# A change to a kernel

A Trainium2 kernel in raw Bass. Each change is traced through the code before it is run; then its result is given, and at the end why.

## The inputs

From the reference program:

~~~python
kernel_name = 'mk_adj_ffn_d1_adj_r2_bff4db'
_drawn_inputs = setup_inputs
def setup_inputs(seed: int=0):
    np.random.seed(seed)
    _w = jnp.asarray
    def _rec_inputs():
        import jax
        import jax.numpy as jnp
        _gk = jax.random.key(seed)
        x = -0.0002928 + 1 * jax.random.normal(jax.random.fold_in(_gk, 1), (64, 128, 128), jnp.float32)
        _w = (1.0 + jnp.arange(128, dtype=jnp.float32)) ** (-0.5)
        _w = _w / _w.mean()
        _pij = jnp.clip(0.03125 * _w[:, None] * _w[None, :], 0.0, 1.0)
        _a = jax.random.uniform(jax.random.fold_in(_gk, 2), (64, 128, 128)) < _pij
        adj = _a.astype(jnp.int32)
        return (x, adj)
    x, adj = _rec_inputs()
    def _L0_gnn_setup():
        import jax, jax.numpy as jnp
        import numpy as np
        ALPHA = 0.2
        NEG_BIG = -9000000000000000.0
        key = jax.random.key(seed)
        k1, k2, k3, k4 = jax.random.split(key, 4)
        B, N, Fin, Fout = (8, 1024, 128, 128)
        h = jax.random.normal(k1, (B, N, Fin), dtype=jnp.float32)
        adj = jax.random.randint(k2, (B, N, N), 0, 2, dtype=jnp.int32)
        gain = 1.414
        limW = gain * np.sqrt(6.0 / (Fin + Fout))
        W = jax.random.uniform(k3, (Fin, Fout), dtype=jnp.float32, minval=-limW, maxval=limW)
        lima = gain * np.sqrt(6.0 / (2 * Fout + 1))
        a = jax.random.uniform(k4, (2 * Fout, 1), dtype=jnp.float32, minval=-lima, maxval=lima)
        return {'h': h, 'adj': adj, 'W': W, 'a': a}
    _L0_gnn_all = _L0_gnn_setup()
    _L0_gnn_in = {k: v for k, v in _L0_gnn_all.items() if k in ('W', 'a')}
    del _L0_gnn_all
    def _L0_ffn_setup():
        import jax, jax.numpy as jnp
        import numpy as np
        D_MODEL = 128
        N_EXPERTS = 16
        HIDDEN = 256
        SCALE = 0.02
        key = jax.random.key(seed)
        ks = jax.random.split(key, 5)
        x = jax.random.normal(ks[0], (4, 4096, D_MODEL), dtype=jnp.float32)
        gate_w = jax.random.normal(ks[1], (D_MODEL, N_EXPERTS), dtype=jnp.float32) * SCALE
        gate_b = jnp.zeros((N_EXPERTS,), dtype=jnp.float32)
        w1 = jax.random.normal(ks[2], (N_EXPERTS, D_MODEL, HIDDEN), dtype=jnp.float32) * SCALE
        w2 = jax.random.normal(ks[3], (N_EXPERTS, D_MODEL, HIDDEN), dtype=jnp.float32) * SCALE
        w3 = jax.random.normal(ks[4], (N_EXPERTS, HIDDEN, D_MODEL), dtype=jnp.float32) * SCALE
        return {'x': x, 'gate_w': gate_w, 'gate_b': gate_b, 'w1': w1, 'w2': w2, 'w3': w3}
    _L0_ffn_all = _L0_ffn_setup()
    _L0_ffn_in = {k: v for k, v in _L0_ffn_all.items() if k in ('gate_w', 'gate_b', 'w1', 'w2', 'w3')}
    del _L0_ffn_all
    return {'x': x, 'adj': adj, 'L0_gnn_W': _L0_gnn_in['W'], 'L0_gnn_a': _L0_gnn_in['a'], 'L0_ffn_gate_w': _L0_ffn_in['gate_w'], 'L0_ffn_gate_b': _L0_ffn_in['gate_b'], 'L0_ffn_w1': _L0_ffn_in['w1'], 'L0_ffn_w2': _L0_ffn_in['w2'], 'L0_ffn_w3': _L0_ffn_in['w3']}
def setup_inputs(seed=0):
    import zlib
    import numpy as np
    out = dict(_drawn_inputs(seed))
    spreads = {'L0_ffn_gate_b': (0.0, 0.8)}
    factors = {'L0_ffn_gate_w': 8.0, 'L0_ffn_w1': 8.0, 'L0_ffn_w2': 8.0, 'L0_ffn_w3': 8.0}
    for name, (base, spread) in spreads.items():
        noise = np.random.default_rng([zlib.crc32(name.encode()), seed]).standard_normal(out[name].shape)
        drawn = base * np.exp(spread * noise) if base else spread * noise
        out[name] = jnp.asarray(drawn.astype(out[name].dtype))
    for name, factor in factors.items():
        out[name] = (out[name] * factor).astype(out[name].dtype)
    return out
~~~

## The kernel

This version passes the check below. Parts that the changes do not touch are left out, as marked.

~~~python
from contextlib import ExitStack
import concourse.bass as bass
from concourse import mybir
F32 = mybir.dt.float32
F32R = mybir.dt.float32r
F16 = mybir.dt.float16
BF16 = mybir.dt.bfloat16
I32 = mybir.dt.int32
U32 = mybir.dt.uint32
ALU = mybir.AluOpType
ACT = mybir.ActivationFunctionType
AX_X = mybir.AxisListType.X
P = 128
# ... lines 14 to 16 left out
def gnn_moe_kernel(nc, x, adj, gnn_w, gnn_a, gate_w, gate_b, w1, w2, w3, out):
    B, N, D = x.shape
    E, _, H = w1.shape
    assert N == P and D == P and H == 2 * P and E == 16
    Q = 4
    GROUPS = B // Q
    TOKENS = B * N
# ... lines 24 to 36 stand in the diff
            return ctx.enter_context(nc.sbuf_tensor(name, shape, dt))
        def sem(name):
            return ctx.enter_context(nc.semaphore(name))
        bank = [ctx.enter_context(nc.psum_tensor(f"bank{i}", [P, 512], F32)) for i in range(8)]
        hT_ps, z_ps, wh_ps, pT_ps, o_ps, h2T_ps, logit_ps, rank_ps = bank
        xT_ps, mlp_ps, gT_ps, y_ps = bank[0:2], bank[2:4], bank[4:6], bank[6:8]
        x_all = sb("x_all", [P, B * D], F32)
# ... lines 44 to 46 left out
        w3s = sb("w3s", [P, E * 2 * D], F32)
        ident = sb("ident", [P, P], F32)
        ident_b = sb("ident_b", [P, P], BF16)
        before = sb("before", [P, P], F16)
# ... lines 51 to 60 stand in the diff
        a_col = sb("a_col", [P, 2], F32)
        a_rep = sb("a_rep", [P, 2, P], F32)
# ... lines 63 to 65 left out
        adj_s = sb("adj_s", [P, 2, Q * N], I32)
        mask = sb("mask", [P, 2, Q * N], BF16)
# ... lines 68 to 80 left out
        neg_e = sb("neg_e", [P, Q * N], F32)
        neg_max = sb("neg_max", [P, 2, Q], F32)
        prob = sb("prob", [P, Q * N], F32)
        row_sum = sb("row_sum", [P, 2, Q], F32)
        inv_sum = sb("inv_sum", [P, Q], F32)
        probT = sb("probT", [P, Q * N], F32)
        v1m = sb("v1m", [P, Q * D], F32)
        exp_v = sb("exp_v", [P, Q * D], F32)
        pre = sb("pre", [P, Q * D], F32)
        pay = sb("pay", [P, 2, K, Q, ROW], F32)
        h2T = sb("h2T", [P, Q * N], F32)
# ... lines 92 to 98 stand in the diff
        count = sb("count", [P, E], F16)
# ... lines 100 to 108 stand in the diff
        ntile_i = sb("ntile_i", [P, E], I32)
        ntile_f = sb("ntile_f", [P, E], F32)
# ... lines 111 to 123 stand in the diff
        silu = sb("silu", [P, 2, H], F32)
# ... lines 125 to 133 stand in the diff
        gnn_in = sem("gnn_in")
        gate_in = sem("gate_in")
        adj_in = [sem(f"adj_in{i}") for i in range(2)]
        w12_in = [sem(f"w12_in{i}") for i in range(2)]
        w3_in = sem("w3_in")
        scattered = [[sem(f"scattered{i}_{k}") for k in range(K)] for i in range(2)]
# ... lines 140 to 147 stand in the diff
        gwT_copied = sem("gwT_copied")
        a_spread = sem("a_spread")
# ... lines 150 to 170 left out
        x2_done = sem("x2_done")
        pay0_done = sem("pay0_done")
        pay1_done = sem("pay1_done")
# ... lines 174 to 192 left out
        gap_done = sem("gap_done")
        each_chosen = sem("each_chosen")
        group_n_done = sem("group_n_done")
        rank_of_done = sem("rank_of_done")
        pos_f_done = sem("pos_f_done")
# ... lines 198 to 208 stand in the diff
        mlp_done = sem("mlp_done")
        silu_done = sem("silu_done")
        hid_done = sem("hid_done")
        hidT_done = sem("hidT_done")
# ... lines 213 to 221 stand in the diff
        def wait_apart(eng, *counts):
            counts = [(s, n if isinstance(n, int) else eng.to_reg(n)) for s, n in counts]
            eng.wait_ge(pool_const, 2)
            for s, n in counts:
                wait(eng, s, n)
        def valid(n, end):
            return not isinstance(n, int) or 0 <= n < end
        def iterations(eng, body):
            for it in range(-2, 4):
                body(it, it % 2)
            with eng.Fori(0, (GROUPS - 6) // 2) as trip:
# ... lines 233 to 236 left out
        def tiles(eng, body):
# ... lines 238 to 246 left out
            for j in range(2):
                body(TILES // U, j)
        def tile_at(trip, j, ahead):
            trip, j = trip + (j + ahead) // U, (j + ahead) % U
            return trip * U + j, trip, j
        def slot_sent(g, slot):
            return 8 * Q * (g - slot)
        def cols(t, g, n=Q * D):
            return t[:, bass.ds(g * n, n)]
        def fill_up(eng, first, end):
            ends = [eng.alloc_register(f"end{e}") for e in range(first, end)]
            eng.wait_ge(end_done, 1)
            eng.reg_load(ends, end_i[0:1, first:end])
            for reg in ends:
                row = eng.snap(reg, donate=True, min_val=0, max_val=E * REGION - P)
                eng.dma_start(rows_dram[bass.ds(row, P), :], zero_rows[:, :]).then_inc(filled, 16)
        block = ctx.enter_context(nc.Block())
        @block.sync
        def _(sp):
            x_v = x.rearrange("b n f -> n b f")
            adj_v = adj.rearrange("b n m -> n b m")
            def load_x(g):
                sp.dma_start(x_all[:, g * Q * D:(g + 1) * Q * D].rearrange("p (q f) -> p q f", q=Q),
                             x_v[:, g * Q:(g + 1) * Q, :]).then_inc(x_in[sum(g >= n for n in X_STARTS[1:])], 16)
            def load_weights(e, slot):
                wait(sp, w12_lo_done, e - 1)
                for w, column in ((w1, 0), (w2, H)):
                    sp.dma_start(w12[:, slot, column:column + H],
                                 w[bass.ds(e, 1), :, :].rearrange("e d h -> (e d) h")).then_inc(w12_in[slot], 16)
                sp.dma_start(w3s[:, bass.ds(e * (2 * D), 2 * D)].rearrange("p (c d) -> p c d", c=2),
                             w3[bass.ds(e, 1), :, :].rearrange("e (c p) d -> p (e c) d", c=2)).then_inc(w3_in, 16)
            def load_adj(g, slot):
                wait(sp, mask_done, g - 1)
                sp.dma_start(adj_s[:, slot, :].rearrange("p (q m) -> p q m", q=Q),
                             adj_v[:, bass.ds(g * Q, Q), :]).then_inc(adj_in[slot], 16)
            load_x(0)
            sp.dma_start(gw[:, :], gnn_w).then_inc(gnn_in, 16)
            sp.dma_start(a_col[:, :], gnn_a.rearrange("(k f) o -> f (k o)", k=2),
                         allow_slow_non_contiguous=True).then_inc(gnn_in, 16)
            load_adj(0, 0)
            load_x(1)
            load_adj(1, 1)
            sp.dma_start(gate_ws[:, :], gate_w).then_inc(gate_in, 16)
            for q in range(Q):
# ... lines 291 to 338 stand in the diff
            nc.gpsimd.memset(ones_h[:, :], 1.0)
            nc.gpsimd.memset(before[:, :], 1.0).then_inc(pool_const, 1)
            pool.wait_ge(pool_const, 1)
            nc.gpsimd.affine_select(out=ident[:, :], in_=ident[:, :], compare_op=ALU.not_equal, fill=1.0,
                                    base=0, pattern=[[-1, P]], channel_multiplier=1)
            nc.gpsimd.affine_select(out=before[:, :], in_=before[:, :], compare_op=ALU.is_gt, fill=0.0,
# ... lines 345 to 358 stand in the diff
                            out=rows_dram, out_offset=bass.IndirectOffsetOnAxis(
                                ap=pos[:, slot, k, q:q + 1].bitcast(U32), axis=0),
                            in_=pay[:, slot, k, q, :], in_offset=None,
                        ).then_inc(scattered[slot][k], 16)
# ... lines 363 to 384 stand in the diff
            pe.wait_ge(gnn_in, 32)
            nc.tensor.transpose(hT_ps[:, 0:P], gw[:, :], ident[:, :]).then_inc(gwT_done, 1)
# ... lines 387 to 392 left out
            def body(it, s):
                g = it
                if valid(g, GROUPS):
                    pe.wait_ge(h_done, g + 1)
                    wait(pe, hT_copied, g)
# ... lines 398 to 401 left out
                if valid(g, GROUPS):
                    pe.wait_ge(pT_copied, g + 1)
                    pe.wait_ge(wh_copied, g + 1)
                    wait(pe, v_done, g)
# ... lines 406 to 410 left out
                if valid(g, GROUPS):
                    pe.wait_ge(pay0_done, g + 1)
                    wait(pe, h2T_copied, g)
# ... lines 414 to 417 left out
                if valid(g, GROUPS):
                    pe.wait_ge(hT_copied, g + 1)
                    wait(pe, e_done, g)
# ... lines 421 to 423 left out
                if valid(g, GROUPS):
                    pe.wait_ge(prob_done, g + 1)
                    wait(pe, pT_copied, g)
# ... lines 427 to 438 left out
                if valid(g, GROUPS):
# ... lines 440 to 442 left out
                    wait(pe, logit_copied, g)
# ... lines 444 to 450 left out
                if valid(g, GROUPS):
                    wait(pe, wh_copied, g)
# ... lines 453 to 457 left out
                if valid(g, GROUPS):
                    pe.wait_ge(chosen_done, g + 1)
                    wait(pe, count_done, g)
                    wait(pe, rank_of_done, g)
                    nc.tensor.matmul(rank_ps[:, 0:Q * E], before[:, :], chosen_h[:, :, :], start=True, stop=False,
                                     skip_group_check=True)
                    nc.tensor.matmul(rank_ps[:, 0:Q * E], ones_h[:, :], count[:, :].unsqueeze(1).to_broadcast([P, Q, E]),
# ... lines 465 to 468 left out
                    last.then_inc(rank_done, 1)
            iterations(pe, body)
# ... lines 471 to 480 stand in the diff
            expert_reg = [pe.alloc_register(f"expert{j}") for j in range(U)]
            expert = {}
            def load_expert(trip, j):
                pe.reg_load(expert_reg[j], table_e[j:j + 1, bass.ds(trip, 1)])
            def read_expert(j):
                expert[j] = pe.snap(expert_reg[j], min_val=0, max_val=E - 1)
            load_expert(0, 0)
            def tile(trip, j):
                n, tr, m = tile_at(trip, j, 2)
                if valid(n, TILES):
                    pe.wait_ge(rows_in[m], tr * 16 + 16)
                    nc.tensor.transpose(xT_ps[m % 2][:, 0:P], rows[:, m, 0:D], ident[:, :]).then_inc(xT_done, 1)
                n, tr, m = tile_at(trip, j, -2)
                if valid(n, TILES):
# ... lines 495 to 498 left out
                    wait(pe, y_copied, n - 1)
# ... lines 500 to 503 left out
                n, tr, m = tile_at(trip, j, -1)
# ... lines 505 to 510 left out
                n, tr, m = tile_at(trip, j, 1)
# ... lines 512 to 519 left out
                n, tr, m = tile_at(trip, j, 2)
# ... lines 521 to 524 left out
        def _(act):
            nc.scalar.preload_act_table_set("natural_log_exp_and_others")
            act.wait_ge(gwT_done, 1)
            nc.scalar.activation(gwT[:, :], hT_ps[:, 0:P], ACT.Copy).then_inc(gwT_copied, 1)
            act.wait_ge(wa_done, 1)
            nc.scalar.activation(wa_rep[:, :, :], z_ps[:, 0:2 * P], ACT.Copy).then_inc(wa_copied, 1)
            def body(it, s):
                g = it
                if valid(g, GROUPS):
                    act.wait_ge(hT_done, g + 1)
                    wait(act, wh_done, g)
                    nc.scalar.activation(hT[:, :], hT_ps[:, :], ACT.Copy).then_inc(hT_copied, 1)
                g = it - 1
                if valid(g, GROUPS):
                    act.wait_ge(e_done, g + 1)
                    wait(act, pT_done, g)
# ... lines 541 to 546 left out
                if valid(g, GROUPS):
                    act.wait_ge(v_done, g + 1)
                    wait(act, x2_done, g)
                    nc.scalar.activation(exp_v[:, :], v1m[:, :], ACT.Exp, bias=ones_e[:, 0:1]).then_inc(exp_done, 1)
                g = it - 3
                if valid(g, GROUPS):
                    act.wait_ge(h2T_done, g + 1)
                    wait(act, logit_done, g)
                    nc.scalar.activation(h2T[:, :], h2T_ps[:, :], ACT.Copy).then_inc(h2T_copied, 1)
                g = it + 1
                if valid(g, GROUPS):
                    wait_apart(act, (rstd_done, g + 1),
                               (hT_done, g))
                    for q in range(Q):
                        last = nc.scalar.activation(h[:, q * D:(q + 1) * D], x_all[:, bass.ds(g * (Q * D) + q * D, D)],
                                                    ACT.Identity, bias=shift[:, Q + q:Q + q + 1],
                                                    scale=rstd[:, Q + q:Q + q + 1])
                    last.then_inc(h_done, 1)
                g = it - 1
                if valid(g, GROUPS):
                    act.wait_ge(pT_done, g + 1)
                    wait(act, o_done, g)
                    nc.scalar.activation(probT[:, :], pT_ps[:, :], ACT.Copy).then_inc(pT_copied, 1)
                g = it
                if valid(g, GROUPS):
                    act.wait_ge(z_done, g + 1)
                    wait(act, e_done, g)
                    nc.scalar.activation(relu_z[:, :], z_ps[:, :], ACT.Relu, scale=1 / ALPHA - 1).then_inc(relu_done, 1)
                if valid(it + 2, GROUPS) or valid(it - 2, GROUPS):
# ... lines 576 to 578 left out
                    nc.scalar.activation(rs0[:, :], lnv[:, :], ACT.Exp, scale=-0.5).then_inc(rs_done, 1)
                e = it - 1
                if valid(e, E):
                    wait_apart(act, (w12_in[1 - s], (e - (1 - s)) * 16 + 32))
                    nc.scalar.activation(w12_split[:, bass.ds(e * W, 2 * H)], w12[:, 1 - s, :], ACT.Copy).then_inc(w12_hi_done, 1)
                g = it
                if valid(g, GROUPS):
# ... lines 586 to 591 stand in the diff
                    if not isinstance(g, int) or g >= 2:
                        counts += [(scattered[s][0], slot_sent(g, s))]
                    wait_apart(act, *counts)
                    for q in range(Q):
                        last = nc.scalar.activation(pay[:, s, 0, q, 0:D], x_all[:, bass.ds(g * (Q * D) + q * D, D)],
# ... lines 597 to 604 stand in the diff
                n, tr, m = tile_at(trip, j, 0)
                if valid(n, TILES):
                    act.wait_ge(mlp_done, n + 1)
                    wait(act, hid_done, n - 1)
                    nc.scalar.activation(silu[:, m % 2, :], mlp_ps[m % 2][:, 0:H], ACT.Silu).then_inc(silu_done, 1)
                n, tr, m = tile_at(trip, j, 2)
                if valid(n, TILES):
                    act.wait_ge(xT_done, n + 1)
                    wait(act, mlp_done, n - 1)
                    nc.scalar.activation(xT_hi[:, m % 2, :], xT_ps[m % 2][:, 0:P], ACT.Copy).then_inc(xT_hi_done, 1)
# ... lines 615 to 637 stand in the diff
            dve.wait_ge(gnn_in, 32)
            for k in range(2):
                last = nc.vector.tensor_copy(a_rep[:, k, :], a_col[:, k:k + 1].to_broadcast([P, P]))
            last.then_inc(a_spread, 1)
            def body(it, s):
                newton = valid(it + 2, GROUPS) or valid(it - 2, GROUPS)
                g = it - 2
                if valid(g, GROUPS):
                    xg = cols(x_all, g)
                    dve.wait_ge(prob_done, g + 1)
                    nc.vector.reciprocal(inv_sum[:, :], row_sum[:, s, :]).then_inc(inv_done, 1)
                    dve.wait_ge(o_done, g + 1)
                    dve.wait_ge(inv_done, g + 1)
                    wait(dve, exp_done, g)
                    nc.vector.tensor_tensor(v1m[:, :].rearrange("p (q d) -> p q d", q=Q),
                                            o_ps[:, :].rearrange("p (q d) -> p q d", q=Q),
                                            inv_sum[:, :].unsqueeze(2).to_broadcast([P, Q, D]),
                                            ALU.mult).then_inc(v_done, 1)
                m = it + 1
                if valid(m, GROUPS):
                    dve.wait_ge(adj_in[1 - s], (m - (1 - s)) * 8 + 16)
                    wait(dve, z_done, m - 1)
                    nc.vector.tensor_scalar(mask[:, 1 - s, :], adj_s[:, 1 - s, :], 0, NEG_BIG, ALU.is_le, ALU.mult)\
                        .then_inc(mask_done, 1)
                if valid(g, GROUPS):
                    dve.wait_ge(v_done, g + 1)
                    nc.vector.scalar_tensor_tensor(pre[:, :], v1m[:, :], -1.0, xg, ALU.max, ALU.add).then_inc(pre_done, 1)
                g = it - 3
                if valid(g, GROUPS):
                    counts = [(pay0_done, g + 1)]
                    if not isinstance(g, int) or g >= 2:
# ... lines 669 to 675 stand in the diff
                    dve.wait_ge(exp_done, g + 1)
                    dve.wait_ge(pre_done, g + 1)
                    nc.vector.scalar_tensor_tensor(xg, exp_v[:, :], 1.0, pre[:, :], ALU.min, ALU.add)\
                        .then_inc(x2_done, 1)
                n = it + 2
                if valid(n, GROUPS):
                    for part, start in enumerate(X_STARTS):
                        if isinstance(n, int) and n == start:
# ... lines 684 to 688 left out
                if valid(g, GROUPS):
                    wait_apart(dve, (x2_done, g + 1))
# ... lines 691 to 707 left out
                if valid(g, GROUPS):
                    dve.wait_ge(logit_done, g + 1)
                    nc.vector.tensor_copy(logits[:, :, :], logit_ps[:, 0:Q * E]).then_inc(logit_copied, 1)
                    wait_apart(dve, (logit_copied, g + 1))
                    for q in range(Q):
# ... lines 713 to 718 stand in the diff
                if newton:
                    dve.wait_ge(rs_done, it + 3)
                    nc.vector.scalar_tensor_tensor(rs1[:, :], mv[:, :, 1], EPS, rs0[:, :], ALU.add, ALU.mult)\
                        .then_inc(rs1_done, 1)
                if valid(g, GROUPS):
                    dve.wait_ge(top_i_done, g + 1)
                    nc.vector.tensor_tensor(
                        chosen[:, :, :, :],
                        expert_no[:, :].unsqueeze(1).unsqueeze(1).to_broadcast([P, K, Q, E]),
                        top_i[:, :, 0:K].rearrange("p q k -> p k q").unsqueeze(3).to_broadcast([P, K, Q, E]),
                        ALU.is_equal).then_inc(each_chosen, 1)
                if newton:
# ... lines 731 to 739 stand in the diff
                    if valid(it + 1, GROUPS):
                        wait(dve, h_done, it + 2)
                    nc.vector.scalar_tensor_tensor(rstd[:, :], rs2[:, :], 1.5, rs0[:, :], ALU.add, ALU.mult)\
                        .then_inc(r_done, 1)
                if valid(g, GROUPS):
                    dve.wait_ge(each_chosen, g + 1)
                    wait(dve, rank_done, g)
                    nc.vector.tensor_tensor(chosen_h[:, :, :], chosen[:, 0, :, :], chosen[:, 1, :, :], ALU.add)\
                        .then_inc(chosen_done, 1)
                if newton:
                    dve.wait_ge(r_done, it + 3)
                    nc.vector.scalar_tensor_tensor(shift[:, :], mv[:, :, 0], -1.0, rstd[:, :], ALU.mult, ALU.mult)\
                        .then_inc(rstd_done, 1)
                if valid(g, GROUPS):
# ... lines 754 to 759 stand in the diff
                               (prob_done, g))
                    for q in range(Q):
                        last = nc.vector.tensor_tensor_reduce(
# ... lines 763 to 768 stand in the diff
                    nc.vector.tensor_tensor(w12_split[:, bass.ds(e * W + 2 * H, 2 * H)], w12[:, 1 - s, :],
                                            w12_split[:, bass.ds(e * W, 2 * H)].bitcast(F32),
                                            ALU.subtract).then_inc(w12_lo_done, 1)
                g = it - 3
                if valid(g, GROUPS):
                    dve.wait_ge(rank_done, g + 1)
                    nc.vector.tensor_tensor(
                        rank_of[:, :, :, :],
                        rank_ps[:, 0:Q * E].rearrange("p (q e) -> p q e", q=Q).unsqueeze(1).to_broadcast([P, K, Q, E]),
# ... lines 778 to 783 stand in the diff
                    nc.vector.tensor_copy(pos[:, 1 - s, :, :], pos_f[:, :, :]).then_inc(pos_done, 1)
            iterations(dve, body)
            dve.wait_ge(total_done, 1)
            nc.vector.tensor_copy(end_i[:, :], rank_ps[:, 0:E]).then_inc(end_done, 1)
            nc.vector.scalar_tensor_tensor(cnt_i[:, :], rank_ps[:, 0:E], float(P - 1), region_no[:, :],
                                           ALU.add, ALU.subtract).then_inc(tab_step, 1)
            dve.wait_ge(tab_step, 1)
            nc.vector.tensor_scalar(ntile_i[:, :], cnt_i[:, :], 7, None, ALU.arith_shift_right).then_inc(tab_step, 1)
            dve.wait_ge(tab_step, 2)
            nc.vector.tensor_copy(ntile_f[:, :], ntile_i[:, :]).then_inc(tab_step, 1)
            dve.wait_ge(tab_step, 3)
            nc.vector.tensor_tensor_scan(last_tile[:, :], ones_e[:, :], ntile_f[:, :], 0.0, ALU.mult, ALU.add)
# ... lines 796 to 825 stand in the diff
                    dve.wait_ge(silu_done, n + 1)
                    wait(dve, hidT_done, n - 1)
                    nc.vector.tensor_tensor(hid[:, m % 2, :], silu[:, m % 2, :], mlp_ps[m % 2][:, H:2 * H], ALU.mult)\
                        .then_inc(hid_done, 1)
                n, tr, m = tile_at(trip, j, -1)
                if valid(n, TILES):
                    dve.wait_ge(hidT_done, n + 1)
                    wait(dve, y_done, n - 1)
                    nc.vector.tensor_copy(hidT[:, m % 2, :], gT_ps[m % 2][:, 0:H]).then_inc(hidT_copied, 1)
                n, tr, m = tile_at(trip, j, 2)
                if valid(n, TILES):
                    dve.wait_ge(xT_hi_done, n + 1)
# ... lines 838 to 864 stand in the diff
    import concourse.bacc as bacc
    from concourse.bass_utils import run_bass_kernel_spmd
    nc = bacc.Bacc("TRN2", target_bir_lowering=False, num_devices=1)
    arrays, args = {}, []
    for name in _INS:
        a = np.ascontiguousarray(inputs[name])
# ... lines 871 to 877 stand in the diff
~~~

## The check

Each version is built for the chip and then run in the instruction-level simulator with its race detector on. The run must end, and the outputs must be finite and agree with the reference within bounds. A version can fail by a data race, a semaphore race, a deadlock, NaN or inf, wrong values, a read of memory that it has not written, or a refusal by the build. The simulator fills memory that was never written with NaN and refuses most reads of bytes that still belong to an earlier tile.

## Change 1, to the kernel above

~~~diff
--- before.py
+++ after.py
@@ -24,13 +24,15 @@
     K = 2
     REGION = TOKENS + P
     assert REGION % P == 0
-    NOWHERE = K * TOKENS
     ROW = D + 4
     U = 16
     TILES = -(-(K * TOKENS // P + E - 1) // U) * U
     COUNT_BASE = REGION // P
+    TRIPS = TILES // U
+    FLIGHT = 4
+    AHEAD = U - FLIGHT
     rows_dram = nc.dram_tensor("dispatched_rows", [E * REGION + P, ROW], F32).ap()
-    result_dram = nc.dram_tensor("expert_results", [K * TOKENS, D], F32).ap()
+    assert tuple(out.shape) == (TOKENS + P, D)
     ctx = ExitStack()
     with ctx:
         def sb(name, shape, dt):
@@ -51,10 +53,10 @@
         ones_h = sb("ones_h", [P, P], F16)
         ones_row = sb("ones_row", [1, P], F32)
         expert_no = sb("expert_no", [P, E], F32)
-        dest_all = sb("dest_all", [P, K, B], I32)
+        token_no = sb("token_no", [P, B], I32)
         eps_col = sb("eps_col", [P, 1], F32)
         zero_rows = sb("zero_rows", [P, ROW], F32)
-        tile_no = sb("tile_no", [P, U], F32)
+        tile_no = sb("tile_no", [U, TRIPS], F32)
         region_no = sb("region_no", [P, E], F32)
         gw = sb("gw", [P, D], F32)
         gwT = sb("gwT", [P, D], F32)
@@ -92,7 +94,7 @@
         logits = sb("logits", [P, Q, E], F32)
         top = sb("top", [P, Q, 8], F32)
         top_i = sb("top_i", [P, Q, 8], U32)
-        gap = sb("gap", [P, B], F32)
+        gap = sb("gap", [P, Q], F32)
         chosen = sb("chosen", [P, K, Q, E], F32)
         chosen_h = sb("chosen_h", [P, Q, E], F16)
         group_n = sb("group_n", [P, E], F32)
@@ -100,9 +102,8 @@
         rank_of = sb("rank_of", [P, K, Q, E], F32)
         pos_f = sb("pos_f", [P, K, Q], F32)
         pos = sb("pos", [P, 2, K, Q], I32)
-        gate = sb("gate", [P, K, B], F32)
-        exp_gap = sb("exp_gap", [P, B], F32)
-        gden = sb("gden", [P, B], F32)
+        exp_gap = sb("exp_gap", [P, Q], F32)
+        gden = sb("gden", [P, Q], F32)
         end_f = sb("end_f", [P, E], F32)
         end_i = sb("end_i", [P, E], I32)
         cnt_i = sb("cnt_i", [P, E], I32)
@@ -111,13 +112,17 @@
         ones_e = sb("ones_e", [P, E], F32)
         last_tile = sb("last_tile", [P, E], F32)
         skip = sb("skip", [P, E], F32)
-        passed = sb("passed", [P, U, E], F32)
-        passed_skip = sb("passed_skip", [P, U, E], F32)
-        tab = sb("tab", [P, 2, U], F32)
-        tab2 = sb("tab2", [P, 2, U], F32)
-        tab3 = sb("tab3", [P, 2, U], F32)
-        table_e = sb("table_e", [U, P], I32)
-        table_r = sb("table_r", [U, P], I32)
+        first_tile = sb("first_tile", [P, E], F32)
+        passed = sb("passed", [U, TRIPS, E], F32)
+        passed_skip = sb("passed_skip", [U, TRIPS, E], F32)
+        begins = sb("begins", [U, TRIPS, E], F32)
+        n_passed = sb("n_passed", [U, TRIPS], F32)
+        skipped = sb("skipped", [U, TRIPS], F32)
+        begun = sb("begun", [U, TRIPS], F32)
+        row_f = sb("row_f", [U, TRIPS], F32)
+        table_e = sb("table_e", [U, TRIPS], I32)
+        table_r = sb("table_r", [U, TRIPS], I32)
+        table_d = sb("table_d", [U, TRIPS], I32)
         rows = sb("rows", [P, U, ROW], F32)
         xT_hi = sb("xT_hi", [P, 2, P], F32R)
         xT_lo = sb("xT_lo", [P, 2, P], F32R)
@@ -125,9 +130,6 @@
         hid = sb("hid", [P, 2, H], F32)
         hidT = sb("hidT", [P, 2, H], F32)
         y = sb("y", [P, U, D], F32)
-        S = 4
-        assert S * K * Q * D == E * 2 * D
-        res = w3s[:, :].rearrange("p (s k n) -> p s k n", s=S, k=K)
         X_STARTS = [0, 1, 3]
         X_COUNTS = [1, 2, GROUPS - 3]
         x_in = [sem(f"x_in{i}") for i in range(3)]
@@ -140,8 +142,8 @@
         filled = sem("filled")
         rows_in = [sem(f"rows_in{i}") for i in range(U)]
         y_out = [sem(f"y_out{i}") for i in range(U)]
-        res_in = [[sem(f"res_in{i}_{k}") for k in range(K)] for i in range(S)]
-        out_done = sem("out_done")
+        x2_out = sem("x2_out")
+        go = sem("go")
         pool_const = sem("pool_const")
         dve_const = sem("dve_const")
         gwT_done = sem("gwT_done")
@@ -198,11 +200,12 @@
         total_done = sem("total_done")
         end_done = sem("end_done")
         tab_step = sem("tab_step")
-        tab_done = sem("tab_done")
-        gate_step = sem("gate_step")
-        tabT_done = sem("tabT_done")
         table_done = sem("table_done")
+        drains_done = sem("drains_done")
         gap_exp = sem("gap_exp")
+        gden_done = sem("gden_done")
+        gate0_done = sem("gate0_done")
+        gate1_done = sem("gate1_done")
         xT_done = sem("xT_done")
         xT_hi_done = sem("xT_hi_done")
         xT_lo_done = sem("xT_lo_done")
@@ -213,9 +216,6 @@
         hidT_copied = sem("hidT_copied")
         y_done = sem("y_done")
         y_copied = sem("y_copied")
-        gated = [sem(f"gated{k}") for k in range(K)]
-        first_added = sem("first_added")
-        sum_done = sem("sum_done")
         def wait(eng, s, value):
             if not isinstance(value, int) or value > 0:
                 eng.wait_ge(s, value)
@@ -291,48 +291,67 @@
                 sp.dma_start(bias_row[:, q, :], gate_b.rearrange("(a e) -> a e", a=1)).then_inc(gate_in, 16)
             for g in range(2, GROUPS):
                 load_x(g)
+            out_v = out[0:TOKENS, :].rearrange("(b n) f -> n b f", n=N)
+            def store_x2(g):
+                sp.wait_ge(x2_done, g + 1)
+                sp.dma_start(out_v[:, g * Q:(g + 1) * Q, :],
+                             x_all[:, g * Q * D:(g + 1) * Q * D].rearrange("p (q f) -> p q f", q=Q)).then_inc(x2_out, 16)
             assert E == GROUPS
             load_weights(0, 0)
-            with sp.Fori(1, GROUPS // 2) as pair:
-                load_adj(pair * 2, 0)
-                load_weights(pair * 2 - 1, 1)
-                load_adj(pair * 2 + 1, 1)
-                load_weights(pair * 2, 0)
+            for m in range(2, GROUPS):
+                load_adj(m, m % 2)
+                load_weights(m - 1, (m - 1) % 2)
+                if m >= 5:
+                    store_x2(m - 5)
             load_weights(E - 1, 1)
             sp.wait_ge(pool_const, 1)
             sp.wait_ge(dve_const, 1)
             sp.dma_start(rows_dram[E * REGION:E * REGION + P, :], zero_rows[:, :]).then_inc(filled, 16)
+            for g in range(GROUPS - 5, GROUPS):
+                store_x2(g)
             fill_up(sp, 0, E // 2)
             def first_row(trip, j):
                 return sp.value_load(table_r[j:j + 1, bass.ds(trip, 1)], min_val=0, max_val=E * REGION)
-            def load_rows(first, trip, j):
-                wait(sp, y_out[j], trip * 16)
+            def load_rows(trip, j, first):
                 sp.dma_start(rows[:, j, :], rows_dram[bass.ds(first, P), :]).then_inc(rows_in[j], 16)
-            AHEAD = 3
+            EARLY = 3
             sp.wait_ge(table_done, 1)
-            firsts = [first_row(0, j) for j in range(AHEAD)]
+            firsts = [first_row(0, j) for j in range(EARLY)]
             sp.wait_ge(filled, 16 * (E + 1))
             for s in scattered[0] + scattered[1]:
                 sp.wait_ge(s, 16 * Q * GROUPS // 2)
+            for j in range(AHEAD):
+                load_rows(0, j, firsts[j] if j < EARLY else first_row(0, j))
+            sp.wait_ge(x2_out, 16 * GROUPS)
+            for s in y_out:
+                sp.wait_ge(s, 16)
+            sp.wait_ge(drains_done, 1)
+            def landed(trip, j, back):
+                trip, j = trip + (j - back) // U, (j - back) % U
+                return y_out[j], trip * 16 + 32
+            def let_go(trip, j):
+                drain = sp.value_load(table_d[j:j + 1, bass.ds(trip, 1)], min_val=0, max_val=16)
+                if not isinstance(trip, int) or trip > 0 or j >= FLIGHT:
+                    sp.wait_ge(*landed(trip, j, FLIGHT))
+                for back in range(FLIGHT - 1, 0, -1):
+                    if not isinstance(trip, int) or trip > 0 or j >= back:
+                        s, count = landed(trip, j, back)
+                        sp.wait_ge(s, drain + (count - 16))
+                sp.sem_inc(go, 1)
+            def step(trip, j):
+                let_go(trip, j)
+                n, tr, m = tile_at(trip, j, AHEAD)
+                if valid(n, TILES):
+                    load_rows(tr, m, first_row(tr, m))
             for j in range(U):
-                load_rows(firsts[j] if j < AHEAD else first_row(0, j), 0, j)
-            with sp.Fori(1, TILES // U) as trip:
+                step(0, j)
+            with sp.Fori(1, TRIPS - 1) as trip:
                 for j in range(U):
-                    load_rows(first_row(trip, j), trip, j)
+                    step(trip, j)
+            for j in range(U):
+                step(TRIPS - 1, j)
             for s in y_out:
-                sp.wait_ge(s, 16 * TILES // U)
-            res_v = result_dram.rearrange("(k b n) d -> n k b d", k=K, n=N)
-            def load_res(g, s):
-                wait(sp, sum_done, g - S + 1)
-                for k in range(K):
-                    sp.dma_start(res[:, s, k, :].rearrange("p (q d) -> p q d", q=Q),
-                                 res_v[:, k, bass.ds(g * Q, Q), :]).then_inc(res_in[s][k], 16)
-            for s in range(S):
-                load_res(s, s)
-            with sp.Fori(1, GROUPS // S) as trip:
-                for s in range(S):
-                    load_res(trip * S + s, s)
-            sp.wait_ge(out_done, 16 * GROUPS)
+                sp.wait_ge(s, 16 * (TRIPS + 1))
         @block.gpsimd
         def _(pool):
             nc.gpsimd.memset(ident[:, :], 0.0)
@@ -345,14 +364,19 @@
                                     base=0, pattern=[[1, P]], channel_multiplier=-1)
             nc.gpsimd.iota(expert_no[:, :], [[1, E]], base=0, channel_multiplier=0,
                            allow_small_or_imprecise_dtypes=True)
-            nc.gpsimd.iota(tile_no[:, :], [[1, U]], base=0, channel_multiplier=U,
+            nc.gpsimd.iota(tile_no[:, :], [[U, TRIPS]], base=0, channel_multiplier=1,
                            allow_small_or_imprecise_dtypes=True)
-            nc.gpsimd.iota(dest_all[:, :, :], [[TOKENS, K], [N, B]], base=0, channel_multiplier=1)
+            nc.gpsimd.iota(token_no[:, :], [[N, B]], base=0, channel_multiplier=1)
+            nc.gpsimd.iota(zero_rows[:, D:ROW].bitcast(I32), [[0, ROW - D]], base=TOKENS, channel_multiplier=1)
             nc.gpsimd.iota(count[:, :], [[COUNT_BASE, E]], base=0, channel_multiplier=0,
                            allow_small_or_imprecise_dtypes=True).then_inc(pool_const, 1)
+            pool.wait_ge(dve_const, 1)
+            for j in range(U):
+                own = slice(j * P // U, (j + 1) * P // U)
+                pool.dma_start(out[TOKENS + own.start:TOKENS + own.stop, :], zero_rows[own, 0:D]).then_inc(y_out[j], 16)
             def scatter(g, slot):
                 wait_apart(pool, (pos_done, g + 1),
-                           (pay1_done, g + 1))
+                           (gate1_done, g + 1))
                 for k in range(K):
                     for q in range(Q):
                         nc.gpsimd.indirect_dma_start(
@@ -363,22 +387,14 @@
             with pool.Fori(0, GROUPS // 2) as pair:
                 scatter(pair * 2, 0)
                 scatter(pair * 2 + 1, 1)
-            def send_y(trip, j):
-                wait_apart(pool, (y_copied, trip * U + (j + 1)))
+            for n in range(TILES):
+                pool.wait_ge(y_copied, n + 1)
+                pool.wait_ge(go, n + 1)
                 nc.gpsimd.indirect_dma_start(
-                    out=result_dram, out_offset=bass.IndirectOffsetOnAxis(
-                        ap=rows[:, j, D:D + 1].bitcast(U32), axis=0),
-                    in_=y[:, j, :], in_offset=None, bounds_check=NOWHERE - 1, oob_is_err=False,
-                ).then_inc(y_out[j], 16)
-            with pool.Fori(0, TILES // U) as trip:
-                for j in range(U):
-                    send_y(trip, j)
-            with pool.Fori(0, GROUPS // S) as trip:
-                for s in range(S):
-                    g = trip * S + s
-                    pool.wait_ge(gated[0], g + 1)
-                    nc.gpsimd.tensor_tensor(cols(x_all, g), cols(x_all, g), res[:, s, 0, :], ALU.add)\
-                        .then_inc(first_added, 1)
+                    out=out, out_offset=bass.IndirectOffsetOnAxis(
+                        ap=rows[:, n % U, D:D + 1].bitcast(U32), axis=0),
+                    in_=y[:, n % U, :], in_offset=None, compute_op=ALU.add,
+                ).then_inc(y_out[n % U], 16)
         @block.tensor
         def _(pe):
             pe.wait_ge(pool_const, 2)
@@ -471,10 +487,6 @@
             pe.wait_ge(count_done, GROUPS)
             pe.wait_ge(pos_done, GROUPS)
             nc.tensor.matmul(rank_ps[:, 0:E], ones_h[:, :], count[:, :], start=True, stop=True).then_inc(total_done, 1)
-            pe.wait_ge(tab_done, 1)
-            for k in range(2):
-                last = nc.tensor.transpose(logit_ps[0:U, k * P:(k + 1) * P], tab3[:, k, :], ident[:, :])
-            last.then_inc(tabT_done, 1)
             pe.wait_ge(table_done, 1)
             pe.wait_ge(w12_lo_done, E)
             pe.wait_ge(w3_in, 16 * E)
@@ -586,6 +598,11 @@
                     act.wait_ge(wh_done, g + 1)
                     wait(act, o_done, g - 1)
                     nc.scalar.activation(wh[:, s, :], wh_ps[:, :], ACT.Copy, bias=-1.0).then_inc(wh_copied, 1)
+                g = it - 3
+                if valid(g, GROUPS):
+                    act.wait_ge(gap_done, g + 1)
+                    wait(act, gate1_done, g)
+                    nc.scalar.activation(exp_gap[:, :], gap[:, :], ACT.Exp).then_inc(gap_exp, 1)
                 g = it - 2
                 if valid(g, GROUPS):
                     counts = [(rstd_done, g + 5)]
@@ -597,8 +614,6 @@
                                                     ACT.Identity, bias=shift[:, q:q + 1], scale=rstd[:, q:q + 1])
                     last.then_inc(pay0_done, 1)
             iterations(act, body)
-            act.wait_ge(gap_done, GROUPS)
-            nc.scalar.activation(exp_gap[:, :], gap[:, :], ACT.Exp).then_inc(gap_exp, 1)
             fill_up(act, E // 2, E)
             nc.scalar.preload_act_table_set("silu_and_others")
             def tile(trip, j):
@@ -615,23 +630,18 @@
                 n, tr, m = tile_at(trip, j, -2)
                 if valid(n, TILES):
                     act.wait_ge(y_done, n + 1)
-                    wait(act, y_out[m], tr * 16)
-                    nc.scalar.activation(y[:, m, :], y_ps[m % 2][:, 0:D], ACT.Copy).then_inc(y_copied, 1)
+                    act.wait_ge(y_out[m], tr * 16 + 16)
+                    nc.scalar.activation(y[:, m, :], y_ps[m % 2][:, 0:D], ACT.Identity,
+                                         scale=rows[:, m, D + 1:D + 2]).then_inc(y_copied, 1)
             tiles(act, tile)
-            out_v = out.rearrange("b n f -> n b f")
-            with act.Fori(0, GROUPS) as g:
-                act.wait_ge(sum_done, g + 1)
-                act.dma_start(out_v[:, bass.ds(g * Q, Q), :],
-                              cols(x_all, g).rearrange("p (q f) -> p q f", q=Q)).then_inc(out_done, 16)
         @block.vector
         def _(dve):
             nc.vector.memset(eps_col[:, :], EPS)
             nc.vector.memset(ones_row[:, :], 1.0)
             nc.vector.memset(ones_e[:, :], 1.0)
             nc.vector.memset(mv[:, :, :], 1.0)
-            nc.vector.memset(pay[:, :, :, :, D + 1:ROW], 0.0)
-            nc.vector.memset(zero_rows[:, 0:D], 0.0)
-            nc.vector.memset(zero_rows[:, D:ROW].bitcast(I32), NOWHERE).then_inc(dve_const, 1)
+            nc.vector.memset(pay[:, :, :, :, D + 2:ROW], 0.0)
+            nc.vector.memset(zero_rows[:, 0:D], 0.0).then_inc(dve_const, 1)
             dve.wait_ge(pool_const, 2)
             nc.vector.tensor_copy(ident_b[:, :], ident[:, :])
             nc.vector.tensor_scalar(region_no[:, :], expert_no[:, :], float(REGION), None, ALU.mult)
@@ -669,7 +679,8 @@
                         counts += [(scattered[1 - s][1], slot_sent(g, 1 - s))]
                     wait_apart(dve, *counts)
                     nc.vector.tensor_copy(pay[:, 1 - s, 1, :, 0:D], pay[:, 1 - s, 0, :, 0:D])
-                    nc.vector.tensor_copy(pay[:, 1 - s, :, :, D].bitcast(I32), dest_all[:, :, bass.ds(g * Q, Q)])\
+                    nc.vector.tensor_copy(pay[:, 1 - s, :, :, D].bitcast(I32),
+                                          token_no[:, bass.ds(g * Q, Q)].unsqueeze(1).to_broadcast([P, K, Q]))\
                         .then_inc(pay1_done, 1)
                 g = it - 2
                 if valid(g, GROUPS):
@@ -713,6 +724,8 @@
                         last = nc.vector.max(top[:, q, :], logits[:, q, :])
                     last.then_inc(top_done, 1)
                     wait_apart(dve, (top_done, g + 1))
+                    wait(dve, gap_exp, g)
+                    nc.vector.tensor_tensor(gap[:, :], top[:, :, 1], top[:, :, 0], ALU.subtract).then_inc(gap_done, 1)
                     for q in range(Q):
                         last = nc.vector.max_index(top_i[:, q, :], top[:, q, :], logits[:, q, :])
                     last.then_inc(top_i_done, 1)
@@ -731,9 +744,6 @@
                     dve.wait_ge(rs1_done, it + 3)
                     nc.vector.scalar_tensor_tensor(rs2[:, :], rs1[:, :], -0.5, rs0[:, :], ALU.mult, ALU.mult)\
                         .then_inc(rs2_done, 1)
-                if valid(g, GROUPS):
-                    nc.vector.tensor_tensor(gap[:, bass.ds(g * Q, Q)], top[:, :, 1], top[:, :, 0], ALU.subtract)\
-                        .then_inc(gap_done, 1)
                 if newton:
                     dve.wait_ge(rs2_done, it + 3)
                     wait(dve, pay0_done, it - 2)
@@ -754,6 +764,8 @@
                     dve.wait_ge(chosen_done, g + 1)
                     nc.vector.tensor_reduce(group_n[:, :], chosen_h[:, :, :].rearrange("p q e -> p e q"),
                                             AX_X, ALU.add).then_inc(group_n_done, 1)
+                    dve.wait_ge(gap_exp, g + 1)
+                    nc.vector.tensor_scalar(gden[:, :], exp_gap[:, :], 1.0, None, ALU.add).then_inc(gden_done, 1)
                 g = it
                 if valid(g, GROUPS):
                     wait_apart(dve, (relu_done, g + 1),
@@ -763,6 +775,10 @@
                             neg_e[:, q * N:(q + 1) * N], z_ps[:, q * N:(q + 1) * N], relu_z[:, q * N:(q + 1) * N],
                             -ALPHA, 3.0e38, ALU.add, ALU.min, neg_max[:, s, q:q + 1])
                     last.then_inc(e_done, 1)
+                g = it - 3
+                if valid(g, GROUPS):
+                    dve.wait_ge(gden_done, g + 1)
+                    nc.vector.reciprocal(pay[:, 1 - s, 0, :, D + 1], gden[:, :]).then_inc(gate0_done, 1)
                 e = it - 1
                 if valid(e, E):
                     wait_apart(dve, (w12_hi_done, e + 1))
@@ -778,6 +794,9 @@
                         chosen[:, :, :, :], ALU.mult).then_inc(rank_of_done, 1)
                     dve.wait_ge(group_n_done, g + 1)
                     nc.vector.tensor_tensor(count[:, :], count[:, :], group_n[:, :], ALU.add).then_inc(count_done, 1)
+                    dve.wait_ge(gate0_done, g + 1)
+                    nc.vector.tensor_tensor(pay[:, 1 - s, 1, :, D + 1], exp_gap[:, :], pay[:, 1 - s, 0, :, D + 1],
+                                            ALU.mult).then_inc(gate1_done, 1)
                     dve.wait_ge(rank_of_done, g + 1)
                     nc.vector.tensor_reduce(pos_f[:, :, :], rank_of[:, :, :, :], AX_X, ALU.add).then_inc(pos_f_done, 1)
                     dve.wait_ge(pos_f_done, g + 1)
@@ -796,30 +815,27 @@
             nc.vector.tensor_scalar(skip[:, :], ntile_f[:, :], -float(P), float(REGION), ALU.mult, ALU.add)\
                 .then_inc(tab_step, 1)
             dve.wait_ge(tab_step, 4)
-            nc.vector.tensor_tensor(passed[:, :, :], tile_no[:, :].unsqueeze(2).to_broadcast([P, U, E]),
-                                    last_tile[:, :].unsqueeze(1).to_broadcast([P, U, E]), ALU.is_ge)\
-                .then_inc(tab_step, 1)
+            def per_expert(t):
+                return t[0:U, :].unsqueeze(1).to_broadcast([U, TRIPS, E])
+            tile_b = tile_no[:, :].unsqueeze(2).to_broadcast([U, TRIPS, E])
+            nc.vector.tensor_tensor(passed[:, :, :], tile_b, per_expert(last_tile), ALU.is_ge).then_inc(tab_step, 1)
+            nc.vector.tensor_tensor(first_tile[:, :], last_tile[:, :], ntile_f[:, :], ALU.subtract)
             dve.wait_ge(tab_step, 5)
-            nc.vector.tensor_tensor(passed_skip[:, :, :], passed[:, :, :],
-                                    skip[:, :].unsqueeze(1).to_broadcast([P, U, E]), ALU.mult)
-            nc.vector.tensor_reduce(tab[:, 0, :], passed[:, :, :], AX_X, ALU.add).then_inc(tab_step, 1)
+            nc.vector.tensor_tensor(passed_skip[:, :, :], passed[:, :, :], per_expert(skip), ALU.mult)
+            nc.vector.tensor_reduce(n_passed[:, :], passed[:, :, :], AX_X, ALU.add).then_inc(tab_step, 1)
             dve.wait_ge(tab_step, 6)
-            nc.vector.tensor_reduce(tab[:, 1, :], passed_skip[:, :, :], AX_X, ALU.add)
-            nc.vector.tensor_scalar(tab3[:, 0, :], tab[:, 0, :], float(E - 1), None, ALU.min).then_inc(tab_step, 1)
+            nc.vector.tensor_reduce(skipped[:, :], passed_skip[:, :, :], AX_X, ALU.add).then_inc(tab_step, 1)
+            nc.vector.tensor_scalar(table_e[:, :], n_passed[:, :], float(E - 1), None, ALU.min)
             dve.wait_ge(tab_step, 7)
-            nc.vector.scalar_tensor_tensor(tab2[:, 1, :], tile_no[:, :], float(P), tab[:, 1, :], ALU.mult, ALU.add)\
+            nc.vector.scalar_tensor_tensor(row_f[:, :], tile_no[:, :], float(P), skipped[:, :], ALU.mult, ALU.add)\
                 .then_inc(tab_step, 1)
             dve.wait_ge(tab_step, 8)
-            nc.vector.tensor_scalar(tab3[:, 1, :], tab2[:, 1, :], float(E * REGION), None, ALU.min).then_inc(tab_done, 1)
-            dve.wait_ge(tabT_done, 1)
-            nc.vector.tensor_copy(table_e[:, :], logit_ps[0:U, 0:P])
-            nc.vector.tensor_copy(table_r[:, :], logit_ps[0:U, P:2 * P]).then_inc(table_done, 1)
-            dve.wait_ge(gap_exp, 1)
-            nc.vector.tensor_scalar(gden[:, :], exp_gap[:, :], 1.0, None, ALU.add).then_inc(gate_step, 1)
-            dve.wait_ge(gate_step, 1)
-            nc.vector.reciprocal(gate[:, 0, :], gden[:, :]).then_inc(gate_step, 1)
-            dve.wait_ge(gate_step, 2)
-            nc.vector.tensor_tensor(gate[:, 1, :], exp_gap[:, :], gate[:, 0, :], ALU.mult).then_inc(gate_step, 1)
+            nc.vector.tensor_scalar(table_r[:, :], row_f[:, :], float(E * REGION), None, ALU.min).then_inc(table_done, 1)
+            nc.vector.tensor_tensor(begins[:, :, :], tile_b, per_expert(first_tile), ALU.is_equal).then_inc(tab_step, 1)
+            dve.wait_ge(tab_step, 9)
+            nc.vector.tensor_reduce(begun[:, :], begins[:, :, :], AX_X, ALU.max).then_inc(tab_step, 1)
+            dve.wait_ge(tab_step, 10)
+            nc.vector.tensor_scalar(table_d[:, :], begun[:, :], 16.0, None, ALU.mult).then_inc(drains_done, 1)
             def tile(trip, j):
                 n, tr, m = tile_at(trip, j, 0)
                 if valid(n, TILES):
@@ -838,27 +854,6 @@
                     nc.vector.tensor_tensor(xT_lo[:, m % 2, :], xT_ps[m % 2][:, 0:P], xT_hi[:, m % 2, :].bitcast(F32),
                                             ALU.subtract).then_inc(xT_lo_done, 1)
             tiles(dve, tile)
-            dve.wait_ge(gate_step, 3)
-            def gate_result(trip, s, k):
-                dve.wait_ge(res_in[s][k], trip * 16 + 16)
-                r = res[:, s, k, :].rearrange("p (q d) -> p q d", q=Q)
-                nc.vector.tensor_tensor(r, r, gate[:, k, bass.ds((trip * S + s) * Q, Q)].unsqueeze(2).to_broadcast([P, Q, D]),
-                                        ALU.mult).then_inc(gated[k], 1)
-            def add_second(g, s):
-                dve.wait_ge(first_added, g + 1)
-                dve.wait_ge(gated[1], g + 1)
-                nc.vector.tensor_tensor(cols(x_all, g), cols(x_all, g), res[:, s, 1, :], ALU.add).then_inc(sum_done, 1)
-            for s in range(S):
-                gate_result(0, s, 0)
-                if s > 0:
-                    add_second(s - 1, s - 1)
-                gate_result(0, s, 1)
-            with dve.Fori(1, GROUPS // S) as trip:
-                for s in range(S):
-                    gate_result(trip, s, 0)
-                    add_second(trip * S + (s - 1), (s - 1) % S)
-                    gate_result(trip, s, 1)
-            add_second(GROUPS - 1, S - 1)
 _INS = ["x", "adj", "L0_gnn_W", "L0_gnn_a", "L0_ffn_gate_w", "L0_ffn_gate_b", "L0_ffn_w1", "L0_ffn_w2", "L0_ffn_w3"]
 def kernel(**inputs):
     import numpy as np
@@ -871,7 +866,7 @@
         arrays[f"in_{name}"] = a
         args.append(nc.dram_tensor(f"in_{name}", a.shape, mybir.dt.from_np(a.dtype), kind="ExternalInput").ap())
     x = arrays["in_x"]
-    args.append(nc.dram_tensor("out", x.shape, mybir.dt.from_np(x.dtype), kind="ExternalOutput").ap())
+    args.append(nc.dram_tensor("out", (x.shape[0] * x.shape[1] + P, x.shape[2]), mybir.dt.from_np(x.dtype), kind="ExternalOutput").ap())
     gnn_moe_kernel(nc, *args)
     r = run_bass_kernel_spmd(nc, [arrays], core_ids=[0])
-    return r.results[0]["out"]
+    return r.results[0]["out"][:x.shape[0] * x.shape[1]].reshape(x.shape)
~~~

### Trace

1. The hunks, in order.
- Constants: `TRIPS`, `FLIGHT = 4`, `AHEAD = 12`. `NOWHERE` and `result_dram` go; `out` becomes `[TOKENS + P, D]`.
- SBUF: `token_no` arrives; `tile_no` and the tables become `[U, TRIPS]`. `gap`, `exp_gap` and `gden` shrink to `[P, Q]`. `gate`, `tab*` and `res` go.
- Semaphores: `x2_out`, `go`, `drains_done`, `gden_done`, `gate0_done`, `gate1_done` arrive; the `res_in`/`gated`/`sum_done` family leaves.
- SP: stores x2 into `out`, gates tile sends by `go`, loads rows 12 ahead.
- Pool: iota into `zero_rows`, zeroes the tail of `out`, sends tiles by accumulate.
- PE: the table transposes go.
- ACT: exp of the gap per group; y scaled by `rows[:, m, D + 1:D + 2]`.
- DVE: gates per group into `pay`, tables built directly, final sum removed.
- Host: slices and reshapes the result.

2. Sizes. TOKENS = 8192, REGION = 8320, E * REGION = 133120. 128 + 15 = 143 rounds up to TILES = 144, so TRIPS = 9. `tile_no[j, trip]` = 16 * trip + j, which matches `table_e[j:j+1, bass.ds(trip, 1)]`. The table had 128 columns and now has 9. The PE calls of `load_expert` past trip 0 are in left-out lines; by `tile_at` and `valid` a legal tile has trip at most 8. The SBUF change is mostly shrinkage.

3. Who writes `zero_rows[:, D:ROW]` before SP reads it? The Pool iota stands after the first `pool_const` increment, and SP waits only `sp.wait_ge(pool_const, 1)`. However, SP earlier executes `load_adj(2, 0)`, waiting `mask_done` >= 1, and DVE reaches its mask only after `dve.wait_ge(pool_const, 2)`. That increment is on the later count iota. The threshold alone is too weak; the mask chain supplies the order. Both fill_up calls follow `end_done`, later still. The tail DMA on Pool reads columns 0:D after `dve_const`.

4. Gates. For g at it = g + 3, slot g % 2 is `1 - s`. DVE waits `gap_exp` g before rewriting `gap`; ACT waits `gap_done` g+1 and `gate1_done` g before rewriting `exp_gap`. `gden` waits `gap_exp` g+1, the reciprocal waits `gden_done` g+1, the product waits `gate0_done` g+1. Each same-engine read after write has its wait, which the Trainium skill's Vector engine page requires. At it = 3 the old-value waits are 0; at it = 10, g = 7 needs 7 and 8; at it = 18, g = 15 needs 15 and 16.

5. Can gate writes overtake the scatter of group g-2? ACT waits `(scattered[s][0], slot_sent(g, s))` before payload 0, and DVE waits `pay0_done` g+1; for payload 1 DVE waits `scattered[1 - s][1]`. For g = 2 the threshold is 64 = 16 * 4. The new scatter waits `gate1_done`; it is incremented later than `pay1_done` on DVE's strict FIFO, so token numbers and row copies are also finished.

6. Does DVE's `gap_exp` wait close a cycle? ACT reaches its exp after h, probT, relu_z, rs0, w12_hi and wh. h needs the previous iteration's `rstd_done`; rs0 was already awaited earlier in the DVE body. wh needs PE's wh matmul, ahead of its `chosen_done` wait. w12_hi needs expert it-1, whose load waits `w12_lo_done` = it-2, reached at iteration it-2. No edge returns to this DVE point.

7. SP's added stores. At m = 5, `store_x2(0)` waits `x2_done` 1, made at it = 2; the adjacent weight load waits for it = m - 2 = 3. The stores lag enough. m = 15 stores group 10, then 11 to 15 follow, making 16 groups and 256 on `x2_out`. DVE no longer changes x_all after x2, so the stores read stable bytes.

8. Tables. `first_tile` has no increment, but later `tab_step` increments 6, 7 and 8 on the same FIFO are awaited before `begins` reads it. `passed_skip` is followed by `n_passed` (6), `skipped` (7), `row_f` (8), `begins` (9), `begun` (10). `table_e` precedes `table_r`, whose increment is `table_done`. Rows beyond the last expert come out at or above 133120 and are clipped to it. The removed transposes took `tabT_done` with them; both DVE reads of `rank_ps` still precede `table_done`, so PE may reuse bank 7.

9. Send counts. Each `y_out[j]` gets 16 from the tail DMA. Tile 0 brings `y_out[0]` to 32; `landed(0, 4, 4)` is `y_out[0]`, 32. At trip 3, j = 2, tile 46 lies four behind tile 50, slot 14, threshold 2 * 16 + 32 = 64: 16 plus three sends. The end wait is 16 * 10 = 160. `go` reaches 144, one per tile. Same-slot sends are 16 tiles apart with at most 4 in flight, so one DMA at a time counts on each semaphore.

10. Row and y slots. Tile n+12 loads into the slot of n-4, just awaited as landed, so offsets and scale are consumed. Trip 0, j = 0 to 3 fills fresh slots 12 to 15; at trip 8 only j < 4 loads, ending at tile 143. ACT waits `y_out[m]` >= tr * 16 + 16, the previous send. ACT and PE wait for rows a few tiles ahead of the one SP releases, but SP loads rows 12 ahead.

11. Two accumulates on one token: the skill's DMA page says a read-modify-write is lost beside another on the same bytes. Tiles of one expert hold distinct tokens. At a tile that begins an expert, `table_d` = 16 raises the waits for the three previous tiles to full, and the fourth is always awaited. With an empty expert, the equality marks the same boundary tile. Initial x2 contents are awaited through `x2_out` before the first `go`. Real token rows are ordered.

12. What of the tail rows? Pad rows carry TOKENS + p, at most 8319, in bounds and unique inside one DMA. Past the last expert every tile loads the same 128 zero rows, and `begins` need not mark them, so up to four accumulates can overlap on `out[8192:8320]`. Their y is 0 times a tiny finite number from integer bits, hence 0; the host drops those rows. Values are unaffected, but actual byte overlap remains, and whether the detector reports same-queue indirect accumulates is not shown.

13. Legality: an accumulating indirect DMA from GpSimd is the permitted path; Identity with a `[P, 1]` scale is already used for h. The payload keeps D+2:ROW zeroed, D and D+1 written.

14. The live ordering, slot and gate questions close. The riskiest access is the accumulate into `out`; `sp.wait_ge(s, drain + (count - 16))` closes it for real tokens. The tail overlap on discarded rows leaves a possible data race. A pass is the more likely forecast.

Verdict before the run: it passes the check (chance of passing: 66 in 100).

### Result

The version failed with a data race.

~~~text
RaceCondition: Single-core race (core 0)
READ(out) without proper synchronization with prior op WRITE(out) that updates y_out9 to 160, but this READ only waited on y_out9 >= 144. Both are SDMA packets (numbered per (queue, engine) ring, over the whole run, in the order their producers registered them): prior is packet #281 on SWDGE queue 0 (qPoolDynamic) engine 4; current is packet #282 on SWDGE queue 0 (qPoolDynamic) engine 0: different SDMA engines of one queue, and nothing but a waited semaphore orders packets across engines. Remedy: wait the earlier DMA's semaphore before issuing the later one, or keep every packet of one destina [cut]
Prior Instruction I-2703 :  PL DMACopy out=[dt.float32@out_set:[[128, 8320], [1, 128]]] in=[dt.float32@y_set+1152:[[2048, 128], [1, 128]], dt.uint32@rows_set+1316:[[2112, 128], [1, 1]], R[Pool_last_index_2701]] queue=qPoolDynamic mode=Copy oob_is_err=True cce_op=AluOpType.add single_packet=False ant_dge_precooked=False  update:S[y_out9]+=16
Current Instruction I-2708 :  PL DMACopy out=[dt.float32@out_set:[[128, 8320], [1, 128]]] in=[dt.float32@y_set+1280:[[2048, 128], [1, 128]], dt.uint32@rows_set+1448:[[2112, 128], [1, 1]], R[Pool_last_index_2706]] queue=qPoolDynamic mode=Copy oob_is_err=True cce_op=AluOpType.add single_packet=False ant_dge_precooked=False  update:S[y_out10]+=16
~~~

## Trying a fix

Step 12 found the overlap. By the send counts, y_out9 reaches 160 with tile 137; tile 138 waited only 144, so its drain was 0. `begins` marks no tile past the last expert unless an empty expert's boundary falls there; tail tiles must drain too.

~~~diff
--- before.py
+++ after.py
@@ -836,4 +836,7 @@
             nc.vector.tensor_reduce(begun[:, :], begins[:, :, :], AX_X, ALU.max).then_inc(tab_step, 1)
             dve.wait_ge(tab_step, 10)
+            nc.vector.scalar_tensor_tensor(begun[:, :], n_passed[:, :], float(E), begun[:, :], ALU.is_ge, ALU.max)\
+                .then_inc(tab_step, 1)
+            dve.wait_ge(tab_step, 11)
             nc.vector.tensor_scalar(table_d[:, :], begun[:, :], 16.0, None, ALU.mult).then_inc(drains_done, 1)
             def tile(trip, j):
~~~

`n_passed` equals E exactly past the last expert, so every tail tile gets a drain of 16 and follows all earlier sends. The maximum keeps the value at 16 even when an empty expert begins there. `n_passed` is covered by the wait for 6, `begun` by 10 and 11. No tile needed by an earlier send waits for a later `go`, so no cycle appears. A hidden fault at the last tiles or in the values is the remaining risk. Chance of passing: 86 in 100.

The patched version passed the check.

The run confirms that `dve.wait_ge(tab_step, 11)` and the rewritten `begun` stop the race with right values; the patched version was not run on a chip. The patch cures the fault: spare tiles still share the tail rows, but their accumulates are now ordered. The patch raises the drain of spare tiles alone, so tile 138 was a spare tile; the patch orders it both after another spare tile and after the last real tile with its pads. It gives up the overlap of up to `FLIGHT` sends among the spare tiles and at the first one. No other place needs mending by the printed lines.

## Why change 1 failed

The deciding rule, on the Trainium skill's DMA page, is that nothing but a waited semaphore orders DMAs across engines. Before the change, spare and pad rows carried `NOWHERE`, which `bounds_check=NOWHERE - 1` dropped, and each real row had its own destination.

On a chip a lost accumulate would lose a zero added to a zero, in rows that the host slices off. By the code, only the checker objects.

The trace in hindsight. Step 12 found the overlap, then excused it because the values are zero and discarded, and because "whether the detector reports same-queue indirect accumulates is not shown". The check fails a version for a data race and names no exception for harmless values. Putting a drain of 0 into the waits at a spare tile would have shown that the previous send need not have landed.

Step 12 also missed a second pairing: the last real tile's pads against the first spare tile, since both carry tokens from 8192. Step 11 followed expert boundaries but not the one after the last expert, where the patched version now drains too. Step 14 let harmless values outweigh an overlap that unfinished sends can reach. The slot counts in step 9 and the harmlessness of the values in step 12 hold on recount.

To carry over. When a pipeline keeps several accumulating DMAs in flight, check padding and spare tiles for repeated destinations as strictly as real rows. The race check goes by bytes and waited counts, and zero or discarded values do not excuse an overlap.
